# A change to a kernel

A Trainium2 kernel in raw Bass. Each change is traced through the code before it is run; then its result is given, and at the end why.

## The inputs

From the reference program:

~~~python
kernel_name = 'mk_xattn_ffn_d4_seqx_r8_a59b2f'
~~~

The reference program's inputs, by name, type and shape:

~~~text
x: float32 [32, 128, 128]
ctx_1024: float32 [32, 128, 128]
L0_xattn_Wg: float32 [128, 8]
L0_xattn_bg: float32 [8]
L0_xattn_W1: float32 [8, 128, 512]
L0_xattn_b1: float32 [8, 512]
L0_xattn_W2: float32 [8, 512, 128]
L0_xattn_b2: float32 [8, 128]
L0_ffn_centroids: float32 [8, 128]
L0_ffn_routing_bias: float32 [8]
L0_ffn_Wfc_r: float32 [8, 512, 128]
L0_ffn_Wproj_r: float32 [8, 128, 512]
L0_ffn_Wfc_sh: float32 [2, 512, 128]
L0_ffn_Wproj_sh: float32 [2, 128, 512]
L1_xattn_Wq: float32 [128, 128]
L1_xattn_bq: float32 [128]
L1_xattn_Wk: float32 [128, 128]
L1_xattn_bk: float32 [128]
L1_xattn_Wv: float32 [128, 128]
L1_xattn_bv: float32 [128]
L1_xattn_Wo: float32 [128, 128]
L1_xattn_bo: float32 [128]
L1_ffn_gate_w: float32 [8, 128]
L1_ffn_fc1_w: float32 [8, 512, 128]
L1_ffn_fc1_b: float32 [8, 1, 512]
L1_ffn_fc2_w: float32 [8, 512, 128]
L1_ffn_fc2_b: float32 [8, 1, 128]
L2_xattn_w_concat: float32 [128, 128]
L2_ffn_weight: float32 [128, 128]
L2_ffn_bias: float32 [128]
L3_xattn_Wq: float32 [16, 128, 8]
L3_xattn_Wk: float32 [16, 128, 8]
L3_xattn_Wv: float32 [16, 128, 8]
L3_xattn_Wo: float32 [128, 128]
L3_ffn_router_w: float32 [32, 128]
L3_ffn_router_bias: float32 [32]
L3_ffn_gate_w: float32 [32, 128, 128]
L3_ffn_up_w: float32 [32, 128, 128]
L3_ffn_down_w: float32 [32, 128, 128]
L3_ffn_sgate_w: float32 [512, 128]
L3_ffn_sup_w: float32 [512, 128]
L3_ffn_sdown_w: float32 [128, 512]
~~~

## The kernel

This version passes the check below. Parts that the changes do not touch are left out, as marked.

~~~python
from contextlib import ExitStack
import numpy as np
import concourse.bass as bass
from concourse import mybir
F32 = mybir.dt.float32
F32R = mybir.dt.float32r
BF16 = mybir.dt.bfloat16
F16 = mybir.dt.float16
FP8 = mybir.dt.float8e4
U32 = mybir.dt.uint32
I32 = mybir.dt.int32
ALU = mybir.AluOpType
ACT = mybir.ActivationFunctionType
AX = mybir.AxisListType
D = 128
TILES = 32
N = TILES * D
CH = 512
CHUNKS = N // CH
TPC = CH // D
# ... lines 21 to 24 left out
HEADS = 16
HD = D // HEADS
PIECES = 3
GROUPS = HEADS // 4
# ... lines 29 to 33 left out
        self.sem, self.base, self.per, self.slots = sem, base, per, slots
        self.credit = per * slots
    def done(self, i):
        return i * self.per + (self.base + self.per * (1 + self.slots))
# ... lines 38 to 41 left out
        self.sem, self.count = sem, 0
# ... lines 43 to 50 left out
    def sb(self, name, shape, dt=F32, ctx=None):
        return (ctx or self.ctx).enter_context(self.nc.sbuf_tensor(name, shape, dt))
    def ps(self, name, ctx, shape=(128, CH), dt=F32):
        return ctx.enter_context(self.nc.psum_tensor(name, list(shape), dt))
    def counter(self, name, items, per=1, slots=2):
        if name not in self.counters:
            self.counters[name] = [self.ctx.enter_context(self.nc.semaphore(f"s_{name}")), 0]
        sem, base = self.counters[name]
        self.counters[name][1] += (items + slots) * per
        return Counter(sem, base, per, slots)
# ... lines 61 to 70 left out
def spread(ap, n):
    return ap.unsqueeze(2).to_broadcast([ap.shape[0], ap.shape[1], n])
def setup_phase(k, x, ctxT, router_w, router_b, logits, turned_bias):
    nc = k.nc
    with ExitStack() as here:
        stage = k.sb("ctx_stage", [128, 2, CH], F32, here)
        wr = k.sb("router_w", [D, 8], F32, here)
        br = k.sb("router_b", [128, 8], F32, here)
        by_column = k.sb("bias_columns", [D, 2, 8], F32, here)
# ... lines 80 to 92 stand in the diff
        made = k.chain("constants")
        block = here.enter_context(nc.Block())
        @block.sync
        def _(sp):
            sp.nop().then_inc(loaded.sem, loaded.credit)
            for a in arrived:
                sp.nop().then_inc(a.sem, a.credit)
            sp.dma_start(wr[:], router_w).then_inc(loaded.sem, 16)
            sp.dma_start(br[:], router_b.partition_broadcast(128)).then_inc(loaded.sem, 16)
            for n, (columns, _) in enumerate(turned_bias):
                sp.dma_start(by_column[:, n], columns).then_inc(loaded.sem, 16)
            with sp.Fori(0, PAIRS) as it:
                for u in range(2):
                    c = it * 2 + u
                    sp.wait_ge(low.sem, low.free(c))
                    sp.sem_inc(k.passed, 1)
# ... lines 109 to 129 stand in the diff
        @block.scalar
        def _(act):
# ... lines 132 to 141 stand in the diff
                dve.nop().then_inc(s.sem, s.credit)
            dve.wait_ge(loaded.sem, loaded.done(3))
            with dve.Fori(0, PAIRS) as it:
                for u in range(2):
                    c = it * 2 + u
                    dve.wait_ge(arrived[u].sem, arrived[u].done(it))
                    hi, lo = (k.context[:, cols(c, TPC), part, :] for part in range(2))
                    tok = stage[:, u].rearrange("p (t q) -> p t q", q=D)
                    dve.tensor_copy(hi, tok).then_inc(high.sem, 1)
                    dve.wait_ge(high.sem, high.done(c))
                    dve.tensor_tensor(lo, tok, hi.bitcast(F32), ALU.subtract).then_inc(low.sem, 1)
                    dve.wait_ge(scored.sem, scored.done(c))
                    dve.tensor_tensor(
                        logits[:, cols(c, TPC * 8)].rearrange("p (t e) -> p t e", e=8),
                        ps[u][:, :TPC * 8].rearrange("p (t e) -> p t e", e=8),
                        br[:].unsqueeze(1).to_broadcast([128, TPC, 8]), ALU.add).then_inc(kept.sem, 1)
        @block.tensor
        def _(pe):
            for s in (scored, bias_turned):
                pe.nop().then_inc(s.sem, s.credit)
            pe.wait_ge(loaded.sem, loaded.done(3))
            pe.wait_ge(unit.sem, unit.done(0))
            for n in range(2):
                last = pe.transpose(psb[:8, D * n:D * n + D], by_column[:, n], k.ident[:])
            last.then_inc(bias_turned.sem, 1)
            with pe.Fori(0, PAIRS) as it:
                for u in range(2):
                    c = it * 2 + u
                    pe.wait_ge(arrived[u].sem, arrived[u].done(it))
                    pe.wait_ge(kept.sem, kept.free(c))
                    for t in range(TPC):
                        last = pe.matmul(ps[u][:, 8 * t:8 * t + 8], stage[:, u, D * t:D * t + D], wr[:],
                                         start=True, stop=True, skip_group_check=True)
                    last.then_inc(scored.sem, 1)
def returned_rows(k, c, count):
    return k.out_rows[c * CH * count:(c + 1) * CH * count].rearrange("(t p j) d -> p t (j d)", p=D, j=count)
def add_rows(k, dve, got, brought, weighed, c, count):
    for m in range(TPC * count):
        j, t = divmod(m, TPC)
        n, i = c * TPC * count + m, c * TPC + t
        if m == 0:
            dve.wait_ge(brought.sem, brought.done(c // 2))
        if j > 0:
# ... lines 185 to 191 stand in the diff
        ystage = k.sb(f"{name}_ystage", [128, 2, CH], F32, here) if add_y else None
        got = k.sb(f"{name}_got", [128, 2, TPC, routed * D], F32, here) if routed else None
        bst = k.sb(f"{name}_bst", [128, 2, TPC, 6], F32, here)
# ... lines 195 to 199 left out
        ring = None if rows else k.sb(f"{name}_xn", [128, 4, TPC, D], F32, here)
# ... lines 201 to 204 left out
        staged = k.counter("staged", CHUNKS * add_y)
        returned = k.counter("returned", CHUNKS * add_y)
        added = k.counter("added", CHUNKS * add_y)
        brought = [k.counter(f"brought{u}", PAIRS, 16) if routed else None for u in range(2)]
        weighed = k.counter("row_weighed", TILES * routed)
# ... lines 210 to 221 left out
        kept = k.counter("kept", CHUNKS * bool(router or quant))
# ... lines 223 to 227 left out
        if router:
            wr_dram, br_dram, E, logits = router
# ... lines 230 to 242 left out
        loaded = k.counter("loaded", n_loads, 16) if n_loads else None
        if send:
            k.early_rows = k.counter("rows_sent_early", send * top, 16, slots=0)
        block = here.enter_context(nc.Block())
# ... lines 247 to 250 left out
        if n_loads or routed:
            @block.sync
            def _(sp):
                if n_loads:
                    sp.nop().then_inc(loaded.sem, loaded.credit)
                if router:
                    sp.dma_start(wr[:], wr_dram).then_inc(loaded.sem, 16)
                    if br_dram is not None:
                        sp.dma_start(br[:], br_dram.partition_broadcast(128)).then_inc(loaded.sem, 16)
                if quant:
                    sp.dma_start(wf[:], w_dram).then_inc(loaded.sem, 16)
                    sp.dma_start(bq[:], b_dram).then_inc(loaded.sem, 16)
                if routed:
                    for u in range(2):
                        sp.nop().then_inc(brought[u].sem, brought[u].credit)
                    for c in range(CHUNKS):
                        if c >= 2:
                            sp.wait_ge(weighed.sem, weighed.done((c - 1) * TPC * routed - 1))
                        sp.dma_start(got[:, c % 2], returned_rows(k, c, routed)).then_inc(brought[c % 2].sem, 16)
                if n_loads:
                    sp.wait_ge(loaded.sem, loaded.done(n_loads - 1))
        @block.scalar
        def _(act):
# ... lines 274 to 276 left out
            if add_y:
                with act.Fori(0, PAIRS) as it:
                    for u in range(2):
# ... lines 280 to 282 left out
                        act.activation(ystage[:, u], k.Y[:, cols(c)], ACT.Copy).then_inc(staged.sem, 1)
# ... lines 284 to 287 left out
            with act.Fori(0, PAIRS) as it:
                for u in range(2):
# ... lines 290 to 295 left out
                    act.activation(xs[:, u], psb[u][:], ACT.Copy).then_inc(taken.sem, 1)
                    if columns and not quant:
                        act.sem_inc(k.passed, 1)
                        act.activation(k.xn[:, 0, cols(c)], psb[u][:], ACT.Copy).then_inc(high.sem, 1)
                if quant:
                    for u in range(2):
                        c = it * 2 + u
                        act.wait_ge(scored.sem, scored.done(c))
                        act.wait_ge(kept.sem, kept.free(c))
                        act.activation(o16[:, u], psl[u][:], ACT.Copy).then_inc(rounded.sem, 1)
        @block.tensor
        def _(pe):
            for s in (returned, turned, scored):
                pe.nop().then_inc(s.sem, s.credit)
            if turns:
# ... lines 311 to 319 left out
                if n_loads:
                    pe.wait_ge(loaded.sem, loaded.done(n_loads - 1))
                if quant:
                    pe.wait_ge(wquant.sem, wquant.done(0))
                for i2 in range(PAIRS // 2):
                    for w in range(2):
# ... lines 326 to 333 left out
                        for u in range(2):
                            c = i2 * 4 + (2 * w + u)
                            if router:
                                pe.wait_ge(taken.sem, taken.done(c))
                                pe.wait_ge(kept.sem, kept.free(c))
# ... lines 339 to 346 left out
        if add_xn:
            @block.gpsimd
            def _(pool):
                pool.nop().then_inc(xn_added.sem, xn_added.credit)
                for c in range(CHUNKS):
                    pool.wait_ge(normed.sem, normed.done(c))
                    here_x = k.X[:, cols(c)].rearrange("p (t d) -> p t d", d=D)
                    pool.tensor_tensor(here_x, here_x, k.rows[:, c * TPC:c * TPC + TPC, :D], ALU.add) \
                        .then_inc(xn_added.sem, 1)
                pool.wait_ge(xn_added.sem, xn_added.done(CHUNKS - 1))
        if send:
            @block.gpsimd
            def _(pool):
                pool.wait_ge(k.blank.sem, k.blank.done(BLANKS_FIRST - 1))
                for c in range(-(-send // TPC)):
                    pool.wait_ge(normed.sem, normed.done(c))
                    send_rows(k, pool, k.rows, top, k.early_rows.sem, range(c * TPC, min(send, c * TPC + TPC)))
        @block.vector
        def _(dve):
            for s in (added, weighed, stats, merged, kept_mv, var_eps, inverted, normed, low, kept, wquant) + \
                    ((high,) if quant else ()):
# ... lines 368 to 373 stand in the diff
                                            ALU.bitwise_and))
                link(dve, dve.tensor_scalar(step[:], step[:], 2.0 ** -6, 1.5 * 2.0 ** 20, ALU.max, ALU.mult))
                link(dve, dve.tensor_tensor(wf[:], wf[:], step[:], ALU.add))
                dve.tensor_tensor(wq[:], wf[:], step[:], ALU.subtract).then_inc(wquant.sem, 1)
            for it in range(PAIRS):
                chunks = [(u, it * 2 + u) for u in range(2)]
                if add_y:
                    for u, c in chunks:
                        dve.wait_ge(returned.sem, returned.done(c))
                        dve.tensor_tensor(k.X[:, cols(c)], k.X[:, cols(c)], psa[u][:], ALU.add).then_inc(added.sem, 1)
                for u, c in chunks:
                    add_rows(k, dve, got[:, u] if routed else None, brought[u], weighed, c, routed)
                for u, c in chunks:
                    if add_y:
                        dve.wait_ge(added.sem, added.done(c))
                    if routed:
                        dve.wait_ge(weighed.sem, weighed.done((c + 1) * TPC * routed - 1))
# ... lines 391 to 420 left out
            def split(w):
# ... lines 422 to 434 left out
                if quant:
                    for u, c in chunks:
                        dve.wait_ge(rounded.sem, rounded.done(c))
                        dve.tensor_scalar(k.Y[:, cols(c)], o16[:, u], bq[:], None, ALU.add).then_inc(kept.sem, 1)
                if router:
                    for u, c in chunks:
                        dve.wait_ge(scored.sem, scored.done(c))
                        out = logits[:, cols(c, TPC * E)]
                        if br_dram is None:
                            dve.tensor_copy(out, psl[u][:, :TPC * E]).then_inc(kept.sem, 1)
                        else:
                            dve.tensor_tensor(out.rearrange("p (t e) -> p t e", e=E),
                                                       psl[u][:, :TPC * E].rearrange("p (t e) -> p t e", e=E),
                                                       br[:].unsqueeze(1).to_broadcast([128, TPC, E]), ALU.add) \
                                                           .then_inc(kept.sem, 1)
# ... lines 450 to 452 left out
                    normalise(w + 1)
                split(w)
NBLOCKS = 96
# ... lines 456 to 476 stand in the diff
    PARTS = N // size
    sort = E > 8
    tpb = size // D
    with ExitStack() as here:
# ... lines 481 to 489 left out
        before = k.sb(f"{name}_before", [128, 128], BF16, here)
# ... lines 491 to 514 left out
        br = k.sb(f"{name}_br", [128, E], F32, here) if bias is not None else None
        loaded = k.counter("loaded", 1, 16) if bias is not None else None
        curves = 2 if rule == "sigmoid" else 1 if rule == "logits" else 1
# ... lines 518 to 524 left out
        early = k.early_rows = k.counter("rows_sent_early", send * top, 16, slots=0)
        masks_ready = k.counter("masks_ready", 1)
        counted = k.counter("counted", 1)
        tabled = k.counter("tabled", 1, slots=0)
        spread_out = k.counter("table_spread", 1, slots=0)
        block = here.enter_context(nc.Block())
        def v3(ap):
# ... lines 532 to 537 stand in the diff
                sp.nop().then_inc(loaded.sem, loaded.credit)
                sp.dma_start(br[:], bias.partition_broadcast(128)).then_inc(loaded.sem, 16)
                sp.wait_ge(loaded.sem, loaded.done(0))
        @block.gpsimd
        def _(pool):
# ... lines 543 to 550 left out
            const(pool, pool.iota(steps[:], [[size, PARTS]], base=0, channel_multiplier=0,
                                  allow_small_or_imprecise_dtypes=True))
            const(pool, pool.memset(full[:], 1.0))
            const(pool, pool.iota(k.rows[:, :, D:D + top], [[top * D, TILES], [1, top]], base=0,
# ... lines 555 to 564 left out
            if send:
                pool.wait_ge(seated.sem, seated.done(0))
                send_rows(k, pool, k.rows, top, early.sem, range(send))
        @block.scalar
        def _(act):
            act.nop().then_inc(curved.sem, curved.credit)
            act.wait_ge(shifted.sem, shifted.done(0))
            if rule == "sigmoid":
                act.activation(val[:], logits[:], ACT.Sigmoid)
                act.activation(work[:], eq[:], ACT.Sigmoid).then_inc(curved.sem, 1)
                act.wait_ge(shifted.sem, shifted.done(1))
                act.activation(tops[:], tops[:], ACT.Exp).then_inc(curved.sem, 1)
            elif rule == "logits" or sort:
                act.activation(tops[:], tops[:], ACT.Exp).then_inc(curved.sem, 1)
            else:
                act.activation(val[:], eq[:], ACT.Exp).then_inc(curved.sem, 1)
        @block.tensor
        def _(pe):
            pe.nop().then_inc(counted.sem, counted.credit)
            pe.wait_ge(consts.sem, consts.done(0))
            pe.wait_ge(masks_ready.sem, masks_ready.done(0))
            per = CH // L
            for b in range(banks):
                lo, hi = b * per, min(E, b * per + per)
                if cap is not None:
                    chosen = bits[:].rearrange("p (j t e) -> p e j t", j=top, e=E)[:, lo:hi]
                else:
                    chosen = by_expert(bits[:])[:, lo:hi]
                pe.matmul(ps_in[b][:, :(hi - lo) * L], before[:], chosen, start=True, stop=True)
                last = pe.matmul(ps_all[b][:, :(hi - lo) * L], ones[:], chosen, start=True, stop=True)
            last.then_inc(counted.sem, 1)
            pe.wait_ge(tabled.sem, tabled.done(0))
            pe.matmul(ps_tab[:, :256], full[:], diag[:].rearrange("p i b -> p (i b)"), start=True, stop=True) \
                .then_inc(spread_out.sem, 1)
        @block.vector
        def _(dve):
            for s in (shifted, masks_ready, seated):
                dve.nop().then_inc(s.sem, s.credit)
            if bias is not None:
                dve.wait_ge(loaded.sem, loaded.done(0))
# ... lines 605 to 609 left out
            elif rule == "softmax" and not sort:
                link(dve, dve.tensor_reduce(red[:], v3(logits[:]), AX.X, ALU.max))
                dve.tensor_tensor(v3(eq[:]), v3(logits[:]), spread(red[:], E), ALU.subtract).then_inc(shifted.sem, 1)
# ... lines 613 to 727 left out
def moe_phase(k, name, kind, E, top, blocks, w_dram, bias=None, shared=0, fixed=0, sent_before=0, blank=False):
# ... lines 729 to 742 left out
    with ExitStack() as here:
# ... lines 744 to 754 left out
        if shared:
# ... lines 756 to 764 left out
            first = k.counter("first_product", 2 * steps)
# ... lines 766 to 771 left out
        per = 16 * (3 if bias else 1)
        sent = k.counter("rows_sent", (TILES - sent_before) * top, 16, slots=0)
        w_in = [k.counter(f"w_in{v}", -(-(loads - v) // RAW), per, slots=0) for v in range(RAW)]
        x_in = [k.counter(f"x_in{v}", -(-(blocks - v) // ROWS_IN), 16, slots=0) for v in range(ROWS_IN)]
        y_out = [k.counter(f"y_out{v}", -(-(blocks - v) // OUT), 16 * TPB, slots=0) for v in range(OUT)]
        placed = k.counter("rows_placed", blocks, slots=0)
        link = k.chain("dve_steps")
        turned = k.counter("x_turned", blocks, slots=0)
        kept = k.counter("x_kept", blocks, slots=0)
        b_first = k.counter("block_first", 2 * blocks, slots=0)
        b_acted = k.counter("block_acted", 2 * blocks, slots=0)
        b_second = k.counter("block_second", blocks, slots=0)
        b_out = k.counter("block_rows", blocks, slots=0)
        block = here.enter_context(nc.Block())
        def load_of(b):
# ... lines 787 to 792 stand in the diff
                    sp.wait_ge(b_second.sem, b_second.done((n - RAW + 1) * many - 1))
                    if bias:
                        sp.wait_ge(b_out.sem, b_out.done((n - RAW + 1) * many - 1))
# ... lines 796 to 799 left out
                if bias:
                    sp.dma_start(b1[:, v], bias[0][:, bass.ds(e * FT, FT)]).then_inc(w_in[v].sem, 16)
                    sp.dma_start(b2[:, v], bias[1][bass.ds(e * D, D)].partition_broadcast(128)) \
                        .then_inc(w_in[v].sem, 16)
            def fetch_rows(b):
# ... lines 805 to 808 left out
                sp.dma_start(xr[:, v], k.in_rows[b * B:b * B + B].rearrange("(t p) d -> p t d", p=D)) \
                    .then_inc(x_in[v].sem, 16)
            for n in range(shared):
                sp.dma_start(raw[:, n], w_dram[:, (E + n) * WC:(E + n + 1) * WC]).then_inc(s_in.sem, 16)
                sp.wait_ge(s_in.sem, s_in.done(n))
# ... lines 814 to 821 stand in the diff
                fetch_rows(b)
            for b in range(blocks):
                if b + ROWS_IN < blocks:
                    fetch_rows(b + ROWS_IN)
                n = b // many + RAW
# ... lines 827 to 833 stand in the diff
            for b in range(blocks):
                pool.wait_ge(placed.sem, placed.done(b))
                pool.wait_ge(b_out.sem, b_out.done(b))
                for i in range(TPB):
                    n = b * TPB + i
                    pool.indirect_dma_start(k.out_rows[:], bass.IndirectOffsetOnAxis(ap=k.ids[:, n:n + 1], axis=0),
                                            yr[:, b % OUT, i], None).then_inc(y_out[b % OUT].sem, 16)
            for v in range(OUT):
                pool.wait_ge(y_out[v].sem, y_out[v].done((blocks - 1 - v) // OUT))
        @block.tensor
        def _(pe):
            def shared_up(t):
                n, c = t % shared, t // shared
                xh, xl = (k.xn[:, part, c * CH:c * CH + CH] for part in range(2))
                pe.wait_ge(low.sem, low.done(n))
                for p in range(2):
# ... lines 850 to 853 left out
                    last.then_inc(first.sem, 1)
# ... lines 855 to 884 left out
            def turn(b):
                pe.wait_ge(x_in[b % ROWS_IN].sem, x_in[b % ROWS_IN].done(b // ROWS_IN))
                if b > 0:
                    pe.wait_ge(kept.sem, kept.done(b - 1))
# ... lines 889 to 891 left out
            def up(b):
                n = load_of(b)
                pe.wait_ge(w_in[n % RAW].sem, w_in[n % RAW].done(n // RAW))
                pe.wait_ge(kept.sem, kept.done(b))
# ... lines 896 to 926 left out
        def _(act):
            def shared_curve(t):
                for p in range(2):
                    act.wait_ge(first.sem, first.done(2 * t + p))
# ... lines 931 to 937 left out
            if shared:
                act.nop().then_inc(acted.sem, acted.credit)
                for n in range(shared):
                    act.wait_ge(s_in.sem, s_in.done(n))
                    act.activation(wh[:, n], raw[:, n], ACT.Copy).then_inc(high.sem, 1)
# ... lines 943 to 960 left out
        def _(dve):
# ... lines 962 to 971 left out
            def add_shared(o):
                dve.wait_ge(zturned.sem, zturned.done(o))
                dve.tensor_tensor(k.X[:, cols(o)], k.X[:, cols(o)], psz[:], ALU.add).then_inc(zout.sem, 1)
# ... lines 975 to 991 left out
            def keep_x(b):
# ... lines 993 to 995 left out
                dve.tensor_copy(xt[:, b % 2], pst[:, :B]).then_inc(kept.sem, 1)
# ... lines 997 to 1024 left out
def gated_phase(k, name, E, top, w_dram, shared, logits, out):
# ... lines 1026 to 1030 left out
    NT = -(-(HALF * D * top // D + E - 1) // 2) * 2
# ... lines 1032 to 1038 left out
    with ExitStack() as here:
# ... lines 1040 to 1070 left out
        before = k.sb(f"{name}_before", [128, 128], BF16, here)
# ... lines 1072 to 1091 left out
        routed = k.counter("routed", 2, slots=0)
# ... lines 1093 to 1100 left out
        first = k.counter("first_product", steps)
# ... lines 1102 to 1112 left out
        kept = k.counter("x_kept", 2 * NT, slots=0)
# ... lines 1114 to 1124 left out
        block = here.enter_context(nc.Block())
# ... lines 1126 to 1141 left out
        def _(sp):
# ... lines 1143 to 1163 left out
            for c in range(CHUNKS):
                sp.wait_ge(finished.sem, finished.done(c))
                sp.dma_start(out[:, cols(c)], k.X[:, cols(c)]).then_inc(stored.sem, 16)
            sp.wait_ge(stored.sem, stored.done(CHUNKS - 1))
        @block.gpsimd
        def _(pool):
# ... lines 1170 to 1179 left out
            for h in range(2):
                pool.wait_ge(routed.sem, routed.done(h))
                for i in range(h * HALF, h * HALF + HALF):
                    for j in range(top):
                        pool.indirect_dma_start(k.in_rows[:],
                                                bass.IndirectOffsetOnAxis(ap=k.sent_to[:, j, i:i + 1], axis=0),
                                                k.rows[:, i], None).then_inc(sent[h].sem, 16)
# ... lines 1187 to 1197 left out
        def _(pe):
# ... lines 1199 to 1207 left out
            def up(t):
# ... lines 1209 to 1215 left out
                done.then_inc(first.sem, 1)
# ... lines 1217 to 1243 left out
            def one(n, stage):
                if stage == "turn":
                    if n % 2 == 0:
                        pe.wait_ge(x_in[n // 2 % XIN].sem, x_in[n // 2 % XIN].done(n // 2 // XIN))
                    if n >= 2:
                        pe.wait_ge(kept.sem, kept.done(n - 2))
                    pe.transpose(pst[n % 2], xr[:, n // 2 % XIN, n % 2], k.ident[:]).then_inc(turned.sem, 1)
                elif stage == "first":
                    pe.wait_ge(kept.sem, kept.done(n))
# ... lines 1253 to 1283 left out
        def _(act):
# ... lines 1285 to 1331 left out
        def _(dve):
# ... lines 1333 to 1460 left out
def attention_phase(k, name, kind, w_q=None, w_k=None, w_v=None, w_o=None, b_q=None, b_k=None, b_v=None, b_o=None,
# ... lines 1462 to 1464 left out
    project = w_q is not None
    scale = float(np.float32(1.0) / np.float32(np.sqrt(np.float32(HD))))
    BPC = TPC
    BODY = 2 * BPC
    NB = GROUPS if stable else 2
    with ExitStack() as here:
# ... lines 1471 to 1473 left out
        ring = k.sb(f"{name}_ring", [128, 2, GROUPS, 4, 2 * D], F32R, here)
# ... lines 1475 to 1489 left out
        if stable:
            ptmp = k.sb(f"{name}_ptmp", [128, CH], F32, here)[:]
            bias = k.sb(f"{name}_bias", [128, 3], F32, here)
# ... lines 1493 to 1501 left out
        loaded = k.counter("loaded", n_loads, 16)
# ... lines 1503 to 1509 left out
        zeroed = k.counter("zeroed", 4)
# ... lines 1511 to 1536 left out
        block = here.enter_context(nc.Block())
        def sweep(eng, chunk_piece, scores, item, after_first=None):
# ... lines 1539 to 1563 left out
        def _(sp):
# ... lines 1565 to 1622 left out
        def _(pool):
# ... lines 1624 to 1679 left out
        def _(pe):
# ... lines 1681 to 1685 left out
            def chunk_piece(i, u, q):
                if not project:
                    return
                c = chunk(i, u)
                n = i * 8 + (4 * u + q)
                pe.wait_ge(piece_out.sem, piece_out.free(n))
                if q == 3:
                    pe.wait_ge(piece_out.sem, piece_out.done(i * 8 + (4 * u + 2)))
                    for t in range(TPC):
                        last = pe.transpose(psm[:, D * t:D * t + D], vtmp[:, D * t:D * t + D], k.ident[:])
                    last.then_inc(pieces.sem, 1)
                    return
                w = order[q] if q < 2 else 2
                w = slice(w * D, w * D + D)
                if q < 2 and order[q] == 0:
                    xh, xl = (k.xn[:, part, cols(c)] for part in range(2))
                else:
                    xh, xl = (k.context[:, cols(c, TPC), part, :] for part in range(2))
                mm3(pe, psm[:], wh[:, w], wl[:, w], xh, xl).then_inc(pieces.sem, 1)
# ... lines 1705 to 1773 left out
        def _(act):
# ... lines 1775 to 1781 left out
            def chunk_piece(i, u, q):
                if q != 2 or not project:
                    return
                n = i * 8 + (4 * u + q)
                act.wait_ge(pieces.sem, pieces.done(n))
                act.wait_ge(piece_out.sem, piece_out.free(n))
                if stable:
                    act.activation(vtmp[:], psm[:], ACT.Identity, bias=bias[:, 2:3]).then_inc(piece_out.sem, 1)
                else:
                    act.activation(vtmp[:], psm[:], ACT.Copy).then_inc(piece_out.sem, 1)
            def scores(i, j, g):
# ... lines 1793 to 1801 left out
                if stable:
                    act.wait_ge(probs.sem, probs.free(n))
                    act.activation(expd[:, g], rot[:, g % 2], ACT.Ln, bias=1.0).then_inc(curve.sem, 1)
# ... lines 1805 to 1809 left out
            def take_raw(i, j):
                act.wait_ge(values.sem, values.done(batch(i, j)))
                act.wait_ge(rawturned.sem, rawturned.free(batch(i, j)))
                act.activation(oraw[:, j % 2], pso[j % 2][:, :2 * D], ACT.Copy).then_inc(rawtaken.sem, 1)
            def take(i, j):
                act.wait_ge(oturned.sem, oturned.done(batch(i, j)))
                act.wait_ge(oproj.sem, oproj.free(batch(i, j)))
                act.activation(ot[:, j % 2], psr[:, :D], ACT.Copy).then_inc(otaken.sem, 1)
            def item(i, j, more, behind):
                for g in range(GROUPS):
                    if g == 0 and behind:
                        take_raw(i, j - 1)
                    if not stable:
                        act.wait_ge(tposed.sem, tposed.done(group(i, j, g)))
                        act.wait_ge(values.sem, values.free(i * BODY + (j + 6)))
                        act.activation(prob[:, j % 2, g], pst[g % 2][:], ACT.Copy).then_inc(probs.sem, 1)
# ... lines 1826 to 1834 left out
        def _(dve):
# ... lines 1836 to 1839 left out
            dve.memset(ring[:, 1].rearrange("p g h q -> p (g h q)").bitcast(F32), 0.0).then_inc(half_zeroed.sem, 1)
            dve.wait_ge(loaded.sem, loaded.done(n_loads - 1))
# ... lines 1842 to 1845 left out
            def chunk_piece(i, u, q):
# ... lines 1847 to 1884 left out
            def front(i, j, g):
# ... lines 1886 to 1893 left out
                dve.tensor_reduce(mx[:, g % 2], s3, AX.X, ALU.max).then_inc(curve.sem, 1)
                dve.wait_ge(curve.sem, curve.done(n))
                dve.wait_ge(exped.sem, exped.free(n))
                dve.tensor_tensor(rot[:, g % 2].rearrange("p (h q) -> p h q", h=4), s3,
                                            spread(mx[:, g % 2], D), ALU.subtract).then_inc(shift.sem, 1)
# ... lines 1899 to 1910 left out
            def normalise(i, j):
# ... lines 1912 to 1918 left out
                dve.tensor_tensor(ost[:, j % 2].rearrange("p (h d) -> p h d", d=HD), o[:, :, :HD],
                                            spread(rs[:, j % 2], HD), ALU.mult).then_inc(onorm.sem, 1)
# ... lines 1921 to 1943 left out
def softmax_phase(k, name, w_q=None, w_k=None, w_v=None, w_o=None, ctx_tok=None):
    nc = k.nc
    project = w_q is not None
    scale = float(np.float32(1.0) / np.float32(np.sqrt(np.float32(HD))))
    BPC = TPC
    BODY = 2 * BPC
    SLOTS = BODY // 2
    QUARTER = 2 * HR
    ROWS = 4 * HD * PIECES
    with ExitStack() as here:
        stat = k.sb(f"{name}_stat", [128, 2, GROUPS, CH], F32R, here)
        ring = k.sb(f"{name}_ring", [128, SLOTS, GROUPS, 4, 2 * D], F32R, here)
# ... lines 1956 to 1961 left out
        own = k.sb(f"{name}_own", [128, HEADS], F32, here)
# ... lines 1963 to 1977 left out
        loaded = k.counter("loaded", n_loads, 16)
# ... lines 1979 to 1985 left out
        zeroed = k.counter("zeroed", 6, slots=0)
        slot_zeroed = k.counter("slot_zeroed", SLOTS - 1, slots=0)
        owned = k.counter("own_rows", SLOTS, slots=0)
# ... lines 1989 to 2011 left out
        block = here.enter_context(nc.Block())
# ... lines 2013 to 2021 left out
        VALUES, KEYS, QUERIES, TURN = range(4)
        def first_pieces(one):
            if project:
                for n in range(7):
                    one(0, n // 4, n % 4)
# ... lines 2027 to 2043 left out
        def _(sp):
            for s in [loaded, mov_out, stat_out] + v_in + stat_in + masked:
                sp.nop().then_inc(s.sem, s.credit)
            if project:
                for n, w in enumerate((w_q, w_k, w_v)):
                    sp.dma_start(wraw[:, n * D:n * D + D], w).then_inc(loaded.sem, 16)
            sp.dma_start(wo[:], w_o).then_inc(loaded.sem, 16)
            def store_queries(c):
                sp.dma_start(stat_rows[:, cols(c, 2 * CH)].rearrange("p (s q) -> p s q", s=2),
                             k.xn[:, :, cols(c)].bitcast(F32)).then_inc(stat_out.sem, 16)
            with sp.Fori(0, CHUNKS // 2) as i:
                for u in range(2):
# ... lines 2056 to 2075 left out
                    for half in range(2):
                        s = 2 * u + half
                        if s == 0:
                            sp.wait_ge(zeroed.sem, zeroed.done(3))
# ... lines 2080 to 2100 left out
        def _(pool):
# ... lines 2102 to 2105 left out
            pool.memset(last_rows, 0.0).then_inc(zeroed.sem, 1)
            pool.wait_ge(zeroed.sem, zeroed.done(0))
            for part in range(2):
                pool.affine_select(out=last_rows, in_=last_rows, compare_op=ALU.not_equal, fill=-1.0, base=-HEADS * part,
                                   pattern=[[-1, HEADS]], channel_multiplier=1).then_inc(zeroed.sem, 1)
                pool.wait_ge(zeroed.sem, zeroed.done(1 + part))
            pool.memset(ring[:ROWS, 0].rearrange("p g h q -> p (g h q)").bitcast(F32), 0.0).then_inc(zeroed.sem, 1)
            pool.wait_ge(zeroed.sem, zeroed.done(3))
            pool.memset(vpad.rearrange("p o h w -> p (o h w)"), 0.0).then_inc(zeroed.sem, 1)
            pool.wait_ge(zeroed.sem, zeroed.done(4))
            pool.memset(vpad[:, :, :, HD:HD + 1], 1.0).then_inc(zeroed.sem, 1)
            pool.wait_ge(zeroed.sem, zeroed.done(5))
# ... lines 2118 to 2132 left out
            def begin():
# ... lines 2134 to 2152 left out
        def _(pe):
            for s in (pieces, max_turned, fit, octets, values, rawturned, oturned, oproj):
                pe.nop().then_inc(s.sem, s.credit)
            def idle_products(count):
                for _ in range(count):
                    pe.matmul(psx[0][:], k.ident[:], k.X[:, :CH], start=True, stop=True)
            if project:
                idle_products(3)
            pe.wait_ge(loaded.sem, loaded.done(n_loads - 1))
            if project:
                pe.wait_ge(wl_done.sem, wl_done.done(0))
            def chunk_piece(i, u, q):
                c, n = chunk(i, u), piece(i, u, q)
                pe.wait_ge(piece_out.sem, piece_out.free(n))
                if q == TURN:
                    for t in range(TPC):
                        last = pe.transpose(psm[:, D * t:D * t + D], tmp[:, 1, D * t:D * t + D], k.ident[:])
                    last.then_inc(pieces.sem, 1)
                    return
                w = {VALUES: 2, KEYS: 1, QUERIES: 0}[q]
                w = slice(w * D, w * D + D)
                if q == QUERIES:
                    xh, xl = (k.xn[:, part, cols(c)] for part in range(2))
                else:
                    xh, xl = (k.context[:, cols(c, TPC), part, :] for part in range(2))
                mm3(pe, psm[:], wh[:, w], wl[:, w], xh, xl).then_inc(pieces.sem, 1)
            def scores(i, j, g):
# ... lines 2180 to 2184 left out
                pe.matmul(pss[g % 2][:], stat[:ROWS, u, g, b * D:b * D + D],
                          ring[:ROWS, s, g, :, D * (b % 2):D * (b % 2) + D], start=True, stop=True).then_inc(score.sem, 1)
# ... lines 2187 to 2192 left out
            def shifted(i, j, g, first):
                u, b, s = j // BPC, j % BPC, j // 2
                if g == 0 and first and j % 2 == 0:
                    pe.wait_ge(owned.sem, owned.done(s))
# ... lines 2197 to 2225 left out
                pe.transpose(psr[:, :D], ost[:, j % 2], k.ident[:]).then_inc(oturned.sem, 1)
            def out(i, j):
                pe.wait_ge(otaken.sem, otaken.done(batch(i, j)))
# ... lines 2229 to 2240 stand in the diff
                    scores(i, j + 1, 0)
                    scores(i, j + 1, 1)
                if behind:
                    times_v(i, j - 1, 1)
                pe.wait_ge(max_kept.sem, max_kept.done(batch(i, j)))
                next_piece(i, j, chunk_piece)
                shifted(i, j, 0, first)
                if more:
                    scores(i, j + 1, 2)
                shifted(i, j, 1, first)
# ... lines 2251 to 2254 left out
                shifted(i, j, 2, first)
# ... lines 2256 to 2271 left out
        def _(act):
# ... lines 2273 to 2275 left out
            def chunk_piece(i, u, q):
                n = piece(i, u, q)
                act.wait_ge(pieces.sem, pieces.done(n))
                if q == TURN:
                    act.wait_ge(padded.sem, padded.free(i * (4 * BPC) + (2 * u * BPC + 7)))
                    act.activation(vx[:, u % 2].rearrange("p b d -> p (b d)"), psm[:], ACT.Copy).then_inc(piece_out.sem, 1)
                    return
                if q != VALUES:
                    act.wait_ge(split_ready.sem, split_ready.free(i * 4 + (2 * u + q - KEYS)))
                act.activation(tmp[:, int(q == VALUES)], psm[:], ACT.Copy).then_inc(piece_out.sem, 1)
            def keep_max(i, j):
                u, b = (j // BPC) % 2, j % BPC
                act.wait_ge(max_turned.sem, max_turned.done(batch(i, j)))
                act.activation(stat[ROWS:, u, :, b * D:b * D + D],
                               psm[ROWS:, :D].unsqueeze(1).to_broadcast([2 * HEADS, GROUPS, D]), ACT.Copy) \
# ... lines 2291 to 2295 left out
            def take_raw(i, j):
                act.wait_ge(values.sem, values.done(batch(i, j)))
                act.wait_ge(rawturned.sem, rawturned.free(batch(i, j)))
                act.activation(oraw[:, j % 2], pso[j % 2][:, :2 * D], ACT.Copy).then_inc(rawtaken.sem, 1)
            def take(i, j):
# ... lines 2301 to 2314 stand in the diff
                for g in range(3):
                    curve(i, j, g)
                if behind:
# ... lines 2318 to 2324 left out
            sweep(act, begin, item)
        @block.vector
        def _(dve):
            for s in (wh_done, wl_done, maxed, max_high, max_split, inverse, onorm, xadded):
                dve.nop().then_inc(s.sem, s.credit)
            if project:
                dve.wait_ge(loaded.sem, loaded.done(n_loads - 1))
# ... lines 2332 to 2337 left out
            def top(i, j, g):
# ... lines 2339 to 2341 left out
                dve.tensor_reduce(mx[:, j % 2, 4 * g:4 * g + 4], pss[g % 2][:].rearrange("p (h q) -> p h q", h=4),
                                  AX.X, ALU.max).then_inc(maxed.sem, 1)
# ... lines 2344 to 2351 left out
            def normalise(i, j):
# ... lines 2353 to 2359 left out
                dve.tensor_tensor(ost[:, j % 2].rearrange("p (h d) -> p h d", d=HD), o[:, :, :HD],
                                  spread(rs[:, j % 2], HD), ALU.mult).then_inc(onorm.sem, 1)
# ... lines 2362 to 2366 left out
            def begin():
# ... lines 2368 to 2384 left out
            sweep(dve, begin, item)
def network(nc, a, out):
    with ExitStack() as ctx, ExitStack() as early:
        k = Core(nc, ctx)
        k.X = k.sb("X", [128, N])
        k.rows = k.sb("Y", [128, TILES, DW])
        k.Y = k.rows[:].rearrange("p t w -> p (t w)")[:, :N]
        k.xn = k.sb("xn", [128, 2, N], F32R)
        k.scratch = k.sb("scratch", [128, N // 2])
# ... lines 2394 to 2397 left out
        k.expert_at = k.sb("expert_at", [128, NBLOCKS])
        k.ids = k.sb("ids", [128, 2 * NBLOCKS], U32)
        k.used = k.sb("used", [128, 2 * NBLOCKS], U32)
        k.slot = k.sb("slot", [128, TPC])
        k.select = k.sb("select", [128, MAXE * D], BF16, early)
        k.context = k.sb("context", [128, TILES, 2, D], F32R, early)
        k.mov_rows, k.stat_rows = (nc.dram_tensor(f"{s}_rows", (128, 2 * N), F32, kind="Internal").ap()
                                   for s in ("mov", "stat"))
        k.in_rows = nc.dram_tensor("in_rows", (IN_ROWS, DW), F32, kind="Internal").ap()
        k.out_rows = nc.dram_tensor("out_rows", (OUT_ROWS, D), F32, kind="Internal").ap()
# ... lines 2408 to 2420 stand in the diff
        moe_phase(k, "m1", "gelu", 8, 2, 39, a["L0f_w"], shared=2, sent_before=2)
        norm_phase(k, "n2", routed=2)
        attention_phase(k, "a1", "stablemax", *(a[f"L1x_W{w}"] for w in "qkvo"), *(a[f"L1x_b{w}"] for w in "qkvo"))
        norm_phase(k, "n3", router=(a["L1f_gT"], None, 8, logits(8)), rows=True, columns=False)
        route_phase(k, "r3", 8, 2, logits(8), "softmax", blocks=32, size=256, cap=2 * N // 8, send=2)
        moe_phase(k, "m3", "relu", 8, 2, 32, a["L1f_w"], bias=(a["L1f_b1"], b2_rows[1]), fixed=4, sent_before=2)
        norm_phase(k, "n4", routed=2)
        softmax_phase(k, "a2", w_o=a["L2x_Wo"], ctx_tok=a["ctx_tok"])
        norm_phase(k, "n5", quant=(a["L2f_wT"], a["L2f_b"]))
        norm_phase(k, "n6", add_y=True)
        softmax_phase(k, "a3", *(a[f"L3x_W{w}"] for w in "qkvo"))
        norm_phase(k, "n7", router=(a["L3f_rT"], a["L3f_rb"], 32, logits(32)), rows=True)
        early.close()
        gated_phase(k, "m7", 32, 4, a["L3f_w"], 4, logits(32), out)
def _lay_out(v):
# ... lines 2436 to 2438 left out
    def first(w):
# ... lines 2440 to 2488 left out
~~~

## The check

Each version is built for the chip and then run in the instruction-level simulator with its race detector on. The run must end, and the outputs must be finite and agree with the reference within bounds. A version can fail by a data race, a semaphore race, a deadlock, NaN or inf, wrong values, a read of memory that it has not written, or a refusal by the build. The simulator fills memory that was never written with NaN and refuses most reads of bytes that still belong to an earlier tile.

## Change 1, to the kernel above

~~~diff
--- before.py
+++ after.py
@@ -80,13 +80,12 @@
         by_row = k.sb("bias_rows", [8, 2, D], F32, here)
         ps = [k.ps(f"ps_logit{u}", here) for u in range(2)]
         psb = k.ps("ps_bias", here)
-        loaded = k.counter("loaded", 6, 16)
+        loaded = k.counter("loaded", 4, 16)
         arrived = [k.counter(f"arrived{u}", PAIRS, 16) for u in range(2)]
         high = k.counter("high", CHUNKS)
         low = k.counter("low", CHUNKS)
         scored = k.counter("scored", CHUNKS)
         kept = k.counter("kept", CHUNKS)
-        cleared = k.counter("cleared", 1)
         unit = k.counter("unit_made", 1)
         bias_turned = k.counter("bias_turned", 1)
         bias_kept = k.counter("bias_kept", 1)
@@ -109,21 +108,19 @@
                     sp.wait_ge(scored.sem, scored.free(c))
                     sp.sem_inc(k.passed, 1)
                     sp.dma_start(stage[:, u], ctxT[:, cols(c)]).then_inc(arrived[u].sem, 16)
-            sp.dma_start(k.X[:, :N // 2], x[:, :N // 2]).then_inc(loaded.sem, 16)
-            sp.dma_start(k.X[:, N // 2:], x[:, N // 2:]).then_inc(loaded.sem, 16)
+            sp.dma_start(k.X[:, :N // 2], x[:, :N // 2]).then_inc(k.x_loaded.sem, 16)
+            sp.dma_start(k.X[:, N // 2:], x[:, N // 2:]).then_inc(k.x_loaded.sem, 16)
             sp.wait_ge(bias_kept.sem, bias_kept.done(0))
             for n, (_, rows) in enumerate(turned_bias):
                 sp.dma_start(rows.rearrange("(e d) -> e d", d=D), by_row[:, n]).then_inc(k.b2_turned.sem, 16)
-            sp.wait_ge(loaded.sem, loaded.done(5))
-            sp.wait_ge(k.b2_turned.sem, k.b2_turned.done(1))
         @block.gpsimd
         def _(pool):
-            for s in (cleared, unit):
+            for s in (unit,):
                 pool.nop().then_inc(s.sem, s.credit)
             made(pool, pool.memset(k.ident[:], 0.0))
             pool.affine_select(out=k.ident[:], in_=k.ident[:], compare_op=ALU.not_equal, fill=1.0,
                                base=0, pattern=[[-1, D]], channel_multiplier=1).then_inc(unit.sem, 1)
-            pool.memset(blank_source(k), 0.0).then_inc(cleared.sem, 1)
+            made(pool, pool.memset(blank_source(k, -1), 0.0))
             made(pool, pool.memset(k.rows[:, :, D:], 0.0))
             made(pool, pool.iota(k.slot[:], [[D, TPC]], base=0, channel_multiplier=1,
                                  allow_small_or_imprecise_dtypes=True))
@@ -132,10 +129,6 @@
             act.nop().then_inc(bias_kept.sem, bias_kept.credit)
             act.wait_ge(bias_turned.sem, bias_turned.done(0))
             act.activation(by_row[:].rearrange("e n d -> e (n d)"), psb[:8, :2 * D], ACT.Copy).then_inc(bias_kept.sem, 1)
-            act.wait_ge(cleared.sem, cleared.done(0))
-            act.wait_ge(kept.sem, kept.done(CHUNKS - 3))
-            for part in range(BLANKS_FIRST):
-                act.dma_start(blank_rows(k, part), blank_source(k)).then_inc(k.blank.sem, 16)
         @block.vector
         def _(dve):
             for s in (high, low, kept):
@@ -185,7 +178,7 @@
             dve.wait_ge(weighed.sem, weighed.done(n - TPC))
         dve.scalar_tensor_tensor(k.X[:, cols(i, D)], got[:, t, cols(j, D)], k.gates[:, j, i:i + 1],
                                  k.X[:, cols(i, D)], ALU.mult, ALU.add).then_inc(weighed.sem, 1)
-def norm_phase(k, name, add_y=False, routed=0, add_xn=False, router=None, quant=None, rows=False, columns=True, send=0, top=0):
+def norm_phase(k, name, add_y=False, routed=0, add_xn=False, router=None, quant=None, rows=False, columns=True, send=0, top=0, arrives=None):
     nc = k.nc
     turns = bool(columns or router or quant)
     with ExitStack() as here:
@@ -368,6 +361,8 @@
                 dve.nop().then_inc(s.sem, s.credit)
             if n_loads:
                 dve.wait_ge(loaded.sem, loaded.done(n_loads - 1))
+            if arrives is not None:
+                dve.wait_ge(arrives.sem, arrives.done(1))
             if quant:
                 link(dve, dve.tensor_scalar(wf[:], wf[:], 448.0, -448.0, ALU.min, ALU.max))
                 link(dve, dve.tensor_scalar(step[:].bitcast(U32), wf[:].bitcast(U32), 0x7F800000, None,
@@ -456,21 +451,21 @@
 TOP = 4
 PAY = 8
 DW = D + PAY
-BLANK = 9 * CH
-BLANKS = 7
-BLANKS_FIRST = 3
-IN_ROWS = BLANK * BLANKS
+BLANKS = (39, 39, 58, 58, 58)
+BLANKS_FIRST = 2
+IN_ROWS = sum(BLANKS) * D
 OUT_ROWS = TOP * N + 95 * 256
 def blank_rows(k, part):
-    return k.in_rows[part * BLANK:part * BLANK + BLANK].rearrange("(p r) d -> p (r d)", p=128)
-def blank_source(k):
-    return k.xn[:].rearrange("p s n -> p (s n)")[:, :BLANK // 128 * DW].bitcast(F32)
+    begin = sum(BLANKS[:part]) * D
+    return k.in_rows[begin:begin + BLANKS[part] * D].rearrange("(p r) d -> p (r d)", p=128)
+def blank_source(k, part):
+    return k.xn[:].rearrange("p s n -> p (s n)")[:, :BLANKS[part] * DW].bitcast(F32)
 def send_rows(k, pool, rows, count, sem, tiles):
     for i in tiles:
         for j in range(count):
             pool.indirect_dma_start(k.in_rows[:], bass.IndirectOffsetOnAxis(ap=k.sent_to[:, j, i:i + 1], axis=0),
                                     rows[:, i], None).then_inc(sem, 16)
-def route_phase(k, name, E, top, logits, rule, blocks, size=CH, bias=None, cap=None, send=0):
+def route_phase(k, name, E, top, logits, rule, blocks, size=CH, bias=None, cap=None, send=0, blank=False):
     nc = k.nc
     W = TILES * E
     L = TILES * (top if cap else 1)
@@ -532,6 +527,12 @@
             return ap.rearrange("p (t e) -> p t e", e=E)
         def by_expert(ap):
             return ap.rearrange("p (t e) -> p e t", e=E)
+        if blank:
+            @block.sync
+            def _(sp):
+                sp.wait_ge(k.x_loaded.sem, k.x_loaded.done(1))
+                for part in range(BLANKS_FIRST):
+                    sp.dma_start(blank_rows(k, part), blank_source(k, part)).then_inc(k.blank.sem, 16)
         if bias is not None:
             @block.sync
             def _(sp):
@@ -787,6 +788,8 @@
             return b // many
         @block.sync
         def _(sp):
+            if blank:
+                sp.wait_ge(k.b2_turned.sem, k.b2_turned.done(1))
             def fetch_weights(n):
                 v = n % RAW
                 if n >= RAW:
@@ -814,8 +817,8 @@
             for n in range(min(RAW, loads)):
                 fetch_weights(n)
             if blank:
-                for part in range(BLANKS_FIRST, BLANKS):
-                    sp.dma_start(blank_rows(k, part), blank_source(k)).then_inc(k.blank_later.sem, 16)
+                for part in range(BLANKS_FIRST, len(BLANKS)):
+                    sp.dma_start(blank_rows(k, part), blank_source(k, part)).then_inc(k.blank_later.sem, 16)
             sp.wait_ge(k.early_rows.sem, k.early_rows.done(sent_before * top - 1))
             sp.wait_ge(sent.sem, sent.done((TILES - sent_before) * top - 1))
             for b in range(ROWS_IN):
@@ -827,7 +830,7 @@
                 if b % many == many - 1 and n < loads:
                     fetch_weights(n)
             if blank:
-                sp.wait_ge(k.blank_later.sem, k.blank_later.done(BLANKS - BLANKS_FIRST - 1))
+                sp.wait_ge(k.blank_later.sem, k.blank_later.done(len(BLANKS) - BLANKS_FIRST - 1))
         @block.gpsimd
         def _(pool):
             send_rows(k, pool, k.rows, top, sent.sem, range(sent_before, TILES))
@@ -2229,12 +2232,17 @@
                 pe.matmul(psr[:, D:2 * D], ot[:, j % 2], wo[:], start=True, stop=True,
                           skip_group_check=True).then_inc(oproj.sem, 1)
             def begin():
-                first_pieces(chunk_piece)
+                def filled_piece(i, u, q):
+                    chunk_piece(i, u, q)
+                    idle_products(2 if q == QUERIES else 1)
+                first_pieces(filled_piece)
                 if project:
                     pe.wait_ge(piece_out.sem, piece_out.done(piece(0, 1, QUERIES)))
-                idle_products(4 if project else 12)
+                idle_products(4 if project else 14)
                 for g in range(GROUPS):
                     scores(0, 0, g)
+                    if g % 2:
+                        idle_products(1)
                 turn_max(0, 0)
             def item(i, j, more, behind, first):
                 if more:
@@ -2301,14 +2309,20 @@
                 act.wait_ge(oturned.sem, oturned.done(batch(i, j)))
                 act.wait_ge(oproj.sem, oproj.free(batch(i, j)))
                 act.activation(ot[:, j % 2], psr[:, :D], ACT.Copy).then_inc(otaken.sem, 1)
+            def own_rows(s):
+                act.activation(ring[ROWS:, s].rearrange("p g h q -> p (g h) q"), spread(own[ROWS:], 2 * D),
+                               ACT.Copy).then_inc(owned.sem, 1)
+            early = 2 if project else SLOTS
             def begin():
+                act.wait_ge(zeroed.sem, zeroed.done(2))
+                own_rows(0)
                 first_pieces(chunk_piece)
-                act.wait_ge(zeroed.sem, zeroed.done(2))
-                for s in range(SLOTS):
-                    act.activation(ring[ROWS:, s].rearrange("p g h q -> p (g h) q"), spread(own[ROWS:], 2 * D),
-                                   ACT.Copy).then_inc(owned.sem, 1)
+                for s in range(1, early):
+                    own_rows(s)
                 keep_max(0, 0)
             def item(i, j, more, behind, first):
+                if first and j % 2 and early <= j // 2 + 2 < SLOTS:
+                    own_rows(j // 2 + 2)
                 if behind:
                     take_raw(i, j - 1)
                 next_piece(i, j, chunk_piece)
@@ -2408,13 +2422,14 @@
         b2_rows = [nc.dram_tensor(f"b2_rows{n}", (8 * D,), F32, kind="Internal").ap() for n in range(2)]
         k.b2_turned = k.counter("b2_turned", 2, 16, slots=0)
         k.blank = k.counter("blank_rows", BLANKS_FIRST, 16, slots=0)
-        k.blank_later = k.counter("blank_rows_later", BLANKS - BLANKS_FIRST, 16, slots=0)
+        k.blank_later = k.counter("blank_rows_later", len(BLANKS) - BLANKS_FIRST, 16, slots=0)
+        k.x_loaded = k.counter("x_loaded", 2, 16, slots=0)
         def logits(E):
             return k.scratch[:, :TILES * E]
         setup_phase(k, a["x"], a["ctxT"], a["L0x_Wg"], a["L0x_bg"], logits(8),
                     ((a["L0x_b2"], b2_rows[0]), (a["L1f_b2"], b2_rows[1])))
-        route_phase(k, "r0", 8, 2, logits(8), "logits", blocks=39, size=256)
-        norm_phase(k, "n0", rows=True, columns=False, send=3, top=2)
+        route_phase(k, "r0", 8, 2, logits(8), "logits", blocks=39, size=256, blank=True)
+        norm_phase(k, "n0", rows=True, columns=False, send=3, top=2, arrives=k.x_loaded)
         moe_phase(k, "m0", "relu", 8, 2, 39, a["L0x_w"], bias=(a["L0x_b1"], b2_rows[0]), sent_before=3, blank=True)
         norm_phase(k, "n1", routed=2, add_xn=True, router=(a["L0f_cT"], None, 8, logits(8)), rows=True)
         route_phase(k, "r1", 8, 2, logits(8), "sigmoid", blocks=39, size=256, bias=a["L0f_rb"], send=2)
~~~

### Trace

1. Hunks in order.
- Setup counters: `loaded` goes from 6 items to 4; `cleared` is gone.
- Setup sync: the two loads of `k.X` increment `k.x_loaded`; the closing waits on `loaded.done(5)` and `k.b2_turned.done(1)` are removed.
- Setup gpsimd: the zeroing of `k.xn` goes on the `made` chain and uses `blank_source(k, -1)`.
- Setup scalar: the blanking DMAs are removed.
- `norm_phase` gains `arrives`, waited on by the Vector engine.
- `BLANKS` becomes a tuple of five parts; `BLANKS_FIRST` is 2.
- `route_phase` gains `blank`, a sync block that issues the first blanking DMAs.
- `moe_phase`: sync waits on `b2_turned` when `blank`; the later parts are 2 to 4.
- `softmax_phase`: more idle products into `psx[0]`; the `own_rows` writes of `ring[ROWS:, s]` are spread out.
- `network`: `x_loaded` with 2 items, per 16, slots 0; r0 gets `blank=True`, n0 gets `arrives`.

2. Count of `loaded`. The increments left are `wr`, `br` and two `by_column` loads, so 4. The credit is 32 and `done(3)` is 3*16 + 16*3 = 96 = 32 + 64. Four items with two slots advance the base by 96, which equals the final value. PE and DVE both wait on `loaded.done(3)`, so nothing on that counter is left in flight at the phase's end.

3. `x_loaded`: slots 0, so `done(1)` = 16 + 16 = 32, the sum of two DMAs. A full sum cannot be met by a partial one. It is created in `network` before `setup_phase` is called, so the name exists.

Who reads `k.X` before 32? Route r0 takes `logits(8)`, which is in `k.scratch`; its printed lines do not touch `k.X`. In n0 the Vector engine does `dve.wait_ge(arrives.sem, arrives.done(1))` ahead of its loop. `add_xn` is false there, so the printed GpSimd reads of X do not run. This closes on the printed lines.

4. Blank sizes. 39+39+58+58+58 = 252, times 128 = 32256 rows, equal to the old 7*4608. Part 1 begins at 4992, part 2 at 9984. `blank_rows` for 39 gives [128, 39*136 = 5304]; the source slice is `[:, :5304]`, a match. For 58 it is 7888, below the 8192 columns of `k.xn`. The memset with part -1 covers 7888, so every later source was written.

m0 has 39 blocks of 256 = 9984 rows, exactly parts 0 and 1. The row sends of n0 wait on `k.blank.done(BLANKS_FIRST - 1)` = 32, two DMAs. Parts 2 to 4 lie above row 9984 and finish under `blank_later.done(2)` = 48, waited on in m0.

5. Zeroed source against the r0 DMAs. The `k.xn` memset is followed on the same chain by the `k.rows` memset and the iota. The chain's body is left out, but a caller such as `link(dve, ...)` uses it between dependent Vector instructions, so it waits. n0 has `columns=False`, so `act.activation(k.xn...)` is not run before m0. No writer of `k.xn` is printed between.

6. Now the removed `sp.wait_ge(k.b2_turned.sem, k.b2_turned.done(1))`. The DMAs are `sp.dma_start(rows.rearrange("(e d) -> e d", d=D), by_row[:, n])`: they read SBUF. `by_row = k.sb("bias_rows", [8, 2, D], F32, here)` belongs to setup's own `ExitStack`. Its 1024 bytes per partition on partitions 0 to 7 are handed back when setup ends.

Which wait now proves that those reads have finished? The only one printed on `b2_turned` is in `moe_phase`, under `if blank:`, in m0. Between the two lie all of r0 and n0.

7. Could another wait cover it? r0's sync waits on `k.x_loaded.done(1)`. The x loads were issued before the `by_row` stores on the same queue, so their completion says nothing about a later store. The Trainium skill's DMA page also says completion is not FIFO per issuing engine, and that the ordering available is the full completion semaphore. The end of `nc.Block` could order the engines' instruction streams, but the passing code put explicit DMA waits at phase ends (`sp.wait_ge(loaded.sem, loaded.done(n_loads - 1))` in norm). Moreover, the change needs x to cross that end, with `arrives` to guard it. So the block's end is no evidence that these DMAs on the sync queue have finished.

8. Does r0 write those bytes? In setup `ctx_stage` takes 4096 bytes, `wr` 32, `br` 32, `by_column` 64; `by_row` sits at about 4224 to 5248 above the start of the phase region. r0 allocates from the same freed region with W = 256: fp32 tiles such as `eq` hold 1024 bytes each, and `val`, `work`, `bits`, `before`, `ones`, `full`, `diag`, `steps`, `tops`, `red` stand beside them. The exact declarations are left out, so the overlap cannot be added up to a byte, but the named tiles plausibly run past 4224.

Their first writers are GpSimd constants and the Vector engine, which never wait on `b2_turned`. n0's `bst` and its other tiles reuse the region too. A write by either of these engines beside an unfinished DMA read of the same SBUF bytes is unordered. On the clock, the two stores queue behind two 1 MiB loads, so they can indeed be late.

9. Destination side: `b2_rows` in DRAM is read in m0 after the moved wait (32 = two stores), and in m3 later. That side closes; only the source side is open.

10. Softmax own rows. With project, `early` = 2 and SLOTS = 4. `begin` writes slots 0 and 1; item j=1 writes slot 2, j=3 writes slot 3, and j=5 gives 4 < 4 false. PE waits `owned.done(s)` at j = 0, 2, 4, 6, so each slot precedes its use. Without project `early` = 4, all are written in `begin` and no item writes. The early wait on `zeroed.done(2)` needs only GpSimd's first three steps, which wait on nothing but `zeroed` itself in the printed lines. `scores` reads `ring[:ROWS]` only, so there is no clash with rows 96 and up.

11. Idle products write `psx[0]` between `scores(0, 0, g)`, which write `pss[g % 2]`. They stand before the first `item`, hence before `shifted`. The declaration of `psx` is left out, so sharing with another bank cannot be settled; PE already wrote it in `begin`. Their read of `k.X` comes before the phase's X additions, which depend on later PE output.

12. Weighing. The counts, blank geometry, X arrival and own-row order hold. The open fault is the freed `by_row`, still read by two stores while r0 refills its bytes with no wait on `b2_turned` before m0. Its one uncertainty is the hidden placement of r0's tiles. The forecast is a data race in SBUF between the bias-row stores and the next phase's writes.

Verdict before the run: it fails with a data race (chance of passing: 30 in 100).

### Result

The version read memory that it had not written, or went out of bounds.

~~~text
RuntimeError: Attempt to read data for sbuf tensor bias_rows (id: 24) accessed memory that's potentially conflicting with
  - r0_tops (line 52, 
~~~

## Trying a fix

Steps 6 and 8 found this: the message's `bias_rows` (id: 24) is `by_row`, still read by a store, and `r0_tops` (line 52, then cut) takes its bytes. Setup must wait for both stores; issuing them before the x loads lets those loads still cross the phase end.

~~~diff
--- before.py
+++ after.py
@@ -109,9 +109,10 @@
                     sp.sem_inc(k.passed, 1)
                     sp.dma_start(stage[:, u], ctxT[:, cols(c)]).then_inc(arrived[u].sem, 16)
-            sp.dma_start(k.X[:, :N // 2], x[:, :N // 2]).then_inc(k.x_loaded.sem, 16)
-            sp.dma_start(k.X[:, N // 2:], x[:, N // 2:]).then_inc(k.x_loaded.sem, 16)
             sp.wait_ge(bias_kept.sem, bias_kept.done(0))
             for n, (_, rows) in enumerate(turned_bias):
                 sp.dma_start(rows.rearrange("(e d) -> e d", d=D), by_row[:, n]).then_inc(k.b2_turned.sem, 16)
+            sp.dma_start(k.X[:, :N // 2], x[:, :N // 2]).then_inc(k.x_loaded.sem, 16)
+            sp.dma_start(k.X[:, N // 2:], x[:, N // 2:]).then_inc(k.x_loaded.sem, 16)
+            sp.wait_ge(k.b2_turned.sem, k.b2_turned.done(1))
         @block.gpsimd
         def _(pool):
~~~

The count 32 on `b2_turned` is the sum of exactly two stores, so both reads of `by_row` end before its bytes are freed. `bias_kept` depends on neither x load nor store, so no cycle arises. No SBUF is added, and the x loads keep their own counter and their wait in n0. What remains is a second fault that the first hid, perhaps in the blanking or in the left-out placement of `psx`. Chance of passing: 84 in 100.

The patched version passed the check.

The run confirms that setup's wait on `b2_turned` removes the refused read; the patched version was not run on a chip. It cures the fault. "Setup must wait" is too strong: an allocation of `by_row` that outlives m0's wait would also do. Given up are the stores' overlap with r0 and n0, and the x loads' issue before `bias_kept`. The reordering itself was not tested alone; the wait counts only the two stores, so it would guard `by_row` without it.

## Why change 1 failed

By the check's text, most reads may not meet bytes of an earlier tile. Before the change, setup's closing wait on `b2_turned` kept it.

On a chip, harm is possible: no printed wait orders r0's writes of `tops` after the store's read, and the skill's DMA page gives the completion semaphore as the ordering an author has. If a write landed first, wrong bias rows would go to DRAM. Not run.

The trace in hindsight. Steps 6 to 8 found the cause. The error is in step 12, which called it "a data race in SBUF". The check's text says that the simulator "refuses most reads of bytes that still belong to an earlier tile", and the result files this case as a read of memory not written or out of bounds. The trace never weighed a data race against such a refusal, though the freed allocation was its own finding.

Step 8's layout, about 4224 to 5248 bytes into the region, fits the sizes of the printed setup tiles if they are placed in order. Its overlap with r0 was left open, and the message names `r0_tops`.

Step 7's remark that x's crossing shows the block's end proves no completion of these DMAs on the sync queue was inference, though the result agrees. Step 11's open point on `psx` is unchanged in the patched version, which passes with the same idle products.

To carry over. When a completion wait for a DMA out of a phase-local SBUF tile is moved to a later phase, check that the tile's allocation lasts until the new wait, or that every later write to its bytes is ordered after the DMA; otherwise this simulator may report the late read as a read of another tile's bytes.
